# A change to a kernel

A Trainium2 kernel in Tile. Each change is traced through the code before it is run; then its result is given, and at the end why.

## The kernel

This version passes the check below. Parts that the changes do not touch are left out, as marked.

~~~python
from contextlib import ExitStack
import numpy as np
import concourse.bass as bass
import concourse.tile as tile
from concourse import mybir
from concourse._compat import with_exitstack
F32 = mybir.dt.float32
I32 = mybir.dt.int32
AF = mybir.ActivationFunctionType
ALU = mybir.AluOpType
AX = mybir.AxisListType
PSUM = bass.MemoryType.PSUM
DRAM = bass.MemoryType.DRAM
PE = mybir.EngineType.PE
P = 128
W = 256
HEADS = 4
DH = 32
NREL = 23
SCALE = DH ** -0.5
NEG = -1.0e30
NPAIR = 16
XC = 131
XW = 272
DEN_LOW, DEN_HIGH = 1.0e-24, 1.0e36
def host_constants():
    ident = np.eye(P, dtype=np.float32)
    gavg = np.zeros((P, P), np.float32)
    for g in range(P // 4):
        gavg[4 * g : 4 * g + 4, 4 * g : 4 * g + 4] = 0.25
    kb = np.zeros((HEADS, 32, 6, 10), np.float32)
    for c in range(10):
        kb[:, c, :, c] = 1.0
# ... lines 34 to 36 left out
    kb[:, 17, :, :4] = NEG
    flag = np.zeros((2, 4 * NPAIR * 4, 2, 4), np.float32)
    flag[0, :, 0] = 1.0
    flag[1, :, 1] = 1.0
    hot = np.zeros((HEADS, 32, 64), np.float32)
    for key in range(64):
        j, i = divmod(key, 6)
        if key < 60:
            if j < 6:
# ... lines 46 to 48 left out
            hot[:, 12 + i, key] = 1.0
        hot[:, 18, key] = 0.0 if j < 6 else NEG
        hot[:, 19, key] = 0.0 if 4 <= j < 10 else NEG
    keep = np.zeros((HEADS, 32, 2, 2), np.float32)
    for e in range(2):
        keep[:, 6 * e : 6 * e + 6, e, 0] = 1.0
# ... lines 55 to 57 left out
    for ch in range(P):
        sel[:, ch % 8, ch] = 1.0
    return {
        "c_ident": ident,
        "c_sel": sel.reshape(P, P),
        "c_gavg": gavg,
        "c_kb": kb.reshape(P, 60),
        "c_flag": flag.reshape(2, 4 * NPAIR, 32),
        "c_hot": hot.reshape(P, 64),
        "c_keep": keep.reshape(P, 4),
    }
class Norms:
    def __init__(self, nc, glob, small, gavg, ns):
        self.nc, self.glob, self.small, self.gavg, self.ns = nc, glob, small, gavg, ns
    def new(self, name, tag):
        return self.glob.tile([P, self.ns * 4, 6], F32, tag=tag, name=name)
    def chunk(self, st, n, t):
        for c in range(t.shape[1] // 2):
            self.nc.vector.bn_stats(
                st[:, n + c, :], t[:, 2 * c : 2 * c + 2, :].rearrange("p a w -> p (a w)")
            )
    def group(self, st, ps_pool, name):
        nc, glob, small, gavg = self.nc, self.glob, self.small, self.gavg
        mv = small.tile([P, 2], F32, tag="mv", name=f"mv_{name}")
        nc.vector.bn_aggr(mv, st.rearrange("p n k -> p (n k)"))
        pm = ps_pool.tile([P, 512], F32, tag="pj", name=f"pm_{name}")
        nc.tensor.matmul(pm[:, 0:1], gavg, mv[:, 0:1], start=True, stop=True)
        mean = glob.tile([P, 1], F32, tag=f"mean_{name}", name=f"mean_{name}")
        nc.vector.tensor_copy(mean, pm[:, 0:1])
        d = small.tile([P, 1], F32, tag="d", name=f"d_{name}")
        nc.vector.tensor_sub(d, mv[:, 0:1], mean)
        q = small.tile([P, 1], F32, tag="q", name=f"q_{name}")
        nc.vector.tensor_mul(q, d, d)
        nc.vector.tensor_add(q, q, mv[:, 1:2])
        pv = ps_pool.tile([P, 512], F32, tag="pj", name=f"pv_{name}")
        nc.tensor.matmul(pv[:, 0:1], gavg, q, start=True, stop=True)
        v = small.tile([P, 1], F32, tag="v", name=f"v_{name}")
        nc.vector.tensor_scalar(v, pv[:, 0:1], 1e-5, None, ALU.add)
        sd = small.tile([P, 1], F32, tag="sd", name=f"sd_{name}")
        nc.scalar.activation(sd, v, AF.Sqrt)
        r0 = small.tile([P, 1], F32, tag="r0", name=f"r0_{name}")
# ... lines 99 to 102 left out
        rstd = glob.tile([P, 1], F32, tag=f"rstd_{name}", name=f"rstd_{name}")
        nc.vector.reciprocal(rstd, r0)
        return mean, rstd
def attention_fast(tc, io, x1_d, norm, st_x, st_y, tags, ends):
    nc = tc.nc
    x = io["x"]
    NB, _, H, _ = x.shape
    NS = H // 8
    NU = 2 * NB * NS
    with ExitStack() as l0:
        cst = l0.enter_context(tc.tile_pool(name="f_cst", bufs=1))
        ps_pj = l0.enter_context(tc.tile_pool(name="f_pj", bufs=4, space=PSUM))
        ps_s = l0.enter_context(tc.tile_pool(name="f_s", bufs=1, space=PSUM))
        def cload(name, src, shape):
            t = cst.tile(shape, F32, tag=f"f_{name}", name=f"f_{name}")
            nc.sync.dma_start(t, src)
            return t
        wqkvT = cload("wqkvT", io["w_qkvT"], [P, 3 * P])
        woT = cload("woT", io["w_outT"], [P, P])
        hot = cload("hot", io["c_hot"], [P, 64])
        keep = cload("keep", io["c_keep"], [P, 4])
        wq_s = cst.tile([P, P], F32, tag="f_wq_s", name="f_wq_s")
        nc.scalar.mul(wq_s, wqkvT[:, 0:P], SCALE)
        wkT = wqkvT[:, P : 2 * P]
        wvT = wqkvT[:, 2 * P : 3 * P]
        xn = [cst.tile([P, 2, 2, XC, 6], F32, tag=f"f_xn{i}", name=f"f_xn{i}") for i in range(2)]
        kt = [
            [cst.tile([P, 2, XC, 6], F32, tag=f"f_kt{r}{i}", name=f"f_kt{r}{i}") for i in range(2)]
            for r in range(2)
        ]
        vt = cst.tile([P, NPAIR, HEADS, 2, 33], F32, tag="f_vt", name="f_vt")
        sc = [ps_s.tile([P, 512], F32, tag=f"s{h}", name=f"f_s{h}") for h in range(HEADS)]
        xq = cst.tile([P, 4, 4, 4, 2 * NPAIR], F32, tag="f_xq", name="f_xq")
        wb = cst.tile([P, 4, 4, HEADS, 32], F32, tag="f_wb", name="f_wb")
        for i in range(2):
            nc.gpsimd.memset(xn[i], 0.0)
            for r in range(2):
                nc.gpsimd.memset(kt[r][i], 0.0)
        nc.gpsimd.memset(vt, 0.0)
        for c in range(2):
            nc.gpsimd.memset(vt[64 * c : 64 * c + 64, :, :, c, 32:33], 1.0)
        nc.gpsimd.memset(wb, 0.0)
        with ExitStack() as setup:
            sp = setup.enter_context(tc.tile_pool(name="f_setup", bufs=6))
            wq_nat = sp.tile([P, P], F32, tag="wq_nat", name="f_wq_nat", bufs=1)
            nc.sync.dma_start(wq_nat, io["w_q"])
            relT = sp.tile([P, 2 * NREL], F32, tag="relT", name="f_relT", bufs=1)
            nc.sync.dma_start(relT, io["relT"])
            g_rel = sp.tile([P, HEADS, 2 * NREL], F32, tag="g_rel", name="f_g_rel", bufs=1)
            for h in range(HEADS):
                pg = ps_pj.tile([P, 512], F32, tag="pj", name=f"f_pg_{h}")
                nc.tensor.matmul(
                    pg[:, : 2 * NREL], wq_nat[32 * h : 32 * h + 32, :],
                    relT[32 * h : 32 * h + 32, :], start=True, stop=True,
                )
                nc.scalar.mul(g_rel[:, h, :], pg[:, : 2 * NREL], SCALE)
            for t in range(4):
                o = 11 - 2 * t
                nc.scalar.copy(wb[:, t, 0, :, 0:6], g_rel[:, :, o : o + 11 : 2])
                nc.scalar.copy(wb[:, t, 0, :, 6:12], g_rel[:, :, o : o + 11 : 2])
                for t1 in range(1, 4):
                    nc.scalar.copy(wb[:, t, t1, :, 0:12], wb[:, t, 0, :, 0:12])
                o = NREL + 11 - 2 * t
                for t2 in range(4):
                    nc.scalar.copy(wb[:, t2, t, :, 12:18], g_rel[:, :, o : o + 11 : 2])
            for s in range(NS):
                t = sp.tile([P, 8, W], F32, tag="sx", name=f"f_sx_0_{s}")
                nc.sync.dma_start(t, x[0, :, 8 * s : 8 * s + 8, :])
                norm.chunk(st_x[0], 4 * s, t)
        rawp = l0.enter_context(tc.tile_pool(name="f_raw", bufs=4))
        x1p = l0.enter_context(tc.tile_pool(name="f_x1", bufs=2))
        wk = l0.enter_context(tc.tile_pool(name="f_wk", bufs=2))
        raws, norms, qs, cfs, pts, ots, rcs = ({} for _ in range(7))
        def stats_chunk(b, c):
            t = rawp.tile([P, 4, W], F32, tag="sx", name=f"f_sx_{b}_{c}", bufs=2)
            nc.sync.dma_start(t, x[b, :, 4 * c : 4 * c + 4, :])
            norm.chunk(st_x[b], 2 * c, t)
        def load_rows(k):
            b, s = divmod(k, NS)
            t = rawp.tile([P, 10, W], F32, tag="raw", name=f"f_raw_{k}")
            n = min(10, H - 8 * s)
            nc.sync.dma_start(t[:, 0:n, :], x[b, :, 8 * s : 8 * s + n, :])
            raws[k] = t
        def normalise(k):
            b, s = divmod(k, NS)
            if s == 0:
                norms[b] = norm.group(st_x[b], ps_pj, f"x{b}")
                st_y[b] = norm.new(f"st_y{b}", tags[(2 * b + 2) % 3])
                if b + 1 < NB:
                    st_x[b + 1] = norm.new(f"st_x{b + 1}", tags[(2 * b + 1) % 3])
            mean, rstd = norms[b]
            cur, prev = xn[k % 2], xn[(k + 1) % 2]
            cells = cur.rearrange("p r c j i -> p (r c) j i")
            if s == 0:
                nc.gpsimd.memset(cells[:, :, :, 0:1], 0.0)
                lo = 0
            else:
                nc.gpsimd.tensor_copy(
                    cells[:, :, :, 0:2], prev.rearrange("p r c j i -> p (r c) j i")[:, :, :, 4:6]
                )
                lo = 1
            hi = min(10, H - 8 * s) // 2
            rows = raws[k].rearrange("p (i r) (j c) -> p c r j i", r=2, c=2)
            for c in range(2):
                nc.vector.tensor_scalar(
                    cur[:, :, c, 1:129, 1 + lo : 1 + hi], rows[:, c, :, :, lo:hi], mean, rstd,
                    ALU.subtract, ALU.mult,
                )
            if hi < 5:
                nc.gpsimd.memset(cells[:, :, :, 1 + hi : 6], 0.0)
            by_place = cells[:, :, 1:129, 1:5].rearrange("p a (m b) i -> p b i a m", b=4)
            for t2 in range(4):
                nc.gpsimd.tensor_copy(xq[:, t2], by_place[:, t2])
        def keys(u):
            k, r = divmod(u, 2)
            s = k % NS
            cur, prev, xt = kt[r][k % 2], kt[r][(k + 1) % 2], xn[k % 2]
            def part(c, lo, hi):
                n = hi - lo
                pk = ps_pj.tile([P, 512], F32, tag="pj", name=f"f_pk_{u}_{c}_{lo}")
                nc.tensor.matmul(
                    pk[:, : n * P], wkT, xt[:, r, c, 1:129, lo:hi], start=True, stop=True
                )
                nc.scalar.copy(
                    cur[:, c, 1:129, lo:hi], pk[:, : n * P].rearrange("p (j i) -> p j i", i=n)
                )
            if s > 0:
                nc.gpsimd.tensor_copy(cur[:, :, :, 0:2], prev[:, :, :, 4:6])
            parts = [(c, 0, 2) for c in range(2)] if s == 0 else []
            return [lambda p=p: part(*p) for p in parts + [(c, 2, 6) for c in range(2)]]
        def queries(u):
            k, r = divmod(u, 2)
            q = wk.tile([P, 2, 512], F32, tag="q", name=f"f_q_{u}")
            qs[u] = q
            def part(c):
                pq = ps_pj.tile([P, 512], F32, tag="pj", name=f"f_pq_{u}_{c}")
                nc.tensor.matmul(
                    pq, wq_s, xn[k % 2][:, r, c, 1:129, 1:5], start=True, stop=True
                )
                nc.scalar.copy(q[:, c, :], pq)
            return [lambda c=c: part(c) for c in range(2)]
        def coefficients(k, t2):
            if t2 == 0:
                cfs[k] = wk.tile([P, 4, NPAIR, 2, 4, 4], F32, tag="cf", name=f"f_cf_{k}")
            cf = cfs[k].rearrange("p a n e b t -> p e b t (a n)")
            bank = []
            def part(t1):
                if t1 == 0:
                    bank.append(ps_pj.tile([P, 512], F32, tag="pj", name=f"f_pa_{k}_{t2}"))
                pa = bank[0]
                nc.tensor.matmul(
                    pa[:, P * t1 : P * t1 + P], wb[:, t2, t1].rearrange("p h x -> p (h x)"),
                    xq[:, t2, t1].rearrange("p a m -> p (a m)"), start=True, stop=True,
                )
                if t1 == 3:
                    by_e = pa.rearrange("p (t m e) -> p e t m", t=4, e=2)
                    nc.scalar.activation(
                        cf[:, 0, t2], by_e[:, 0], AF.Identity, bias=keep[:, 1:2], scale=keep[:, 0:1]
                    )
                    nc.vector.tensor_scalar(
                        cf[:, 1, t2], by_e[:, 1], keep[:, 2:3], keep[:, 3:4], ALU.mult, ALU.add
                    )
            return [lambda t=t: part(t) for t in range(4)]
        def values(u, j):
            k, r = divmod(u, 2)
            xt = xn[k % 2].rearrange("p r c j i -> p r c (j i)")
            bank = []
            def part(n):
                if n == 0:
                    bank.append(ps_pj.tile([P, 512], F32, tag="pj", name=f"f_pv_{u}_{j}"))
                pv = bank[0]
                for c in range(2):
                    o = 48 * (4 * j + n)
                    nc.tensor.matmul(
                        pv[64 * c : 64 * c + 64, P * n : P * n + P], xt[:, r, c, o : o + 64], wvT,
                        start=True, stop=True,
                    )
                if n == 3:
                    for c in range(2):
                        rows = slice(64 * c, 64 * c + 64)
                        (nc.vector.tensor_copy if c else nc.scalar.copy)(
                            vt[rows, 4 * j : 4 * j + 4, :, c, 0:32],
                            pv[rows].rearrange("p (n h d) -> p n h d", n=4, h=HEADS),
                        )
            return [lambda n=n: part(n) for n in range(4)]
        def biases(u):
            k, r = divmod(u, 2)
            for h in range(HEADS):
                rows = slice(32 * h, 32 * h + 32)
                for c in range(2):
                    nc.tensor.matmul(
                        sc[h][64 * c : 64 * c + 64, :], hot[rows, :],
                        cfs[k].rearrange("p a n e b t -> p a (n e b t)")[rows, 2 * r + c],
                        start=True, stop=False, skip_group_check=True,
                    )
        def scores(u, half):
            k, r = divmod(u, 2)
            keys_k = kt[r][k % 2].rearrange("p c j i -> p c (j i)")
            for n in range(8 * half, 8 * half + 8):
                for h in range(HEADS):
                    rows = slice(32 * h, 32 * h + 32)
                    for c in range(2):
                        nc.tensor.matmul(
                            sc[h][64 * c : 64 * c + 64, 32 * n : 32 * n + 32],
                            keys_k[rows, c, 48 * n : 48 * n + 64], qs[u][rows, c, 32 * n : 32 * n + 32],
                            start=False, stop=n == NPAIR - 1, skip_group_check=True,
                        )
            if half:
                pts[u] = wk.tile([P, HEADS, 512], F32, tag="p", name=f"f_p_{u}", bufs=1)
                for h in range(HEADS):
                    nc.scalar.activation(pts[u][:, h], sc[h], AF.Exp)
        def attend(u):
            p = pts.pop(u)
            on = wk.tile([P, 2, NPAIR, 32], F32, tag="on", name=f"f_on_{u}", bufs=1)
            k, r = divmod(u, 2)
            if r == 0:
                rcs[0] = wk.tile([P, 2, NPAIR, 2, 1], F32, tag="rc", name=f"f_rc_{k}")
            for lo, hi in ((0, 6), (6, 11), (11, NPAIR)):
                bank = ps_pj.tile([P, 512], F32, tag="pj", name=f"f_o_{u}_{lo}")
                po = bank[:, 0 : 66 * (hi - lo)].rearrange("p (n c d) -> p n c d", c=2, d=33)
                for n in range(lo, hi):
                    for h in range(HEADS):
                        nc.tensor.matmul(
                            po[32 * h : 32 * h + 32, n - lo], p[:, h, 32 * n : 32 * n + 32],
                            vt[:, n, h], start=True, stop=True,
                        )
                rc = rcs[0][:, r, lo:hi]
                nc.vector.reciprocal(rc, po[:, :, :, 32:33])
                nc.vector.tensor_tensor(
                    on[:, :, lo:hi].rearrange("p c n d -> p n c d"), po[:, :, :, 0:32],
                    rc.to_broadcast([P, hi - lo, 2, 32]), ALU.mult,
                )
            for c in range(2):
                ot = wk.tile([P, 512], F32, tag=f"ot{c}", name=f"f_ot_{u}_{c}", bufs=1)
                nc.vector.transpose(ot, on[:, c].rearrange("p n d -> p (n d)"))
                ots[u, c] = ot
            if r == 1:
                flat = rcs[0].rearrange("p a b c d -> p (a b c d)")
                ok = wk.tile([P, 4 * NPAIR], F32, tag="ok", name=f"f_ok_{k}")
                nc.vector.tensor_scalar(ok, flat, 1.0 / DEN_HIGH, None, ALU.is_ge)
                nc.vector.scalar_tensor_tensor(ok, flat, 1.0 / DEN_LOW, ok, ALU.is_le, ALU.mult)
                nc.vector.tensor_reduce(ends[:, k : k + 1], ok, AX.X, ALU.min)
        def project(u):
            k, r = divmod(u, 2)
            b, s = divmod(k, NS)
            x1 = x1p.tile([P, 4, W], F32, tag="x1", name=f"f_x1_{u}")
            for c in range(2):
                py = ps_pj.tile([P, 512], F32, tag="pj", name=f"f_py_{u}_{c}")
                nc.tensor.matmul(py, woT, ots.pop((u, c)), start=True, stop=True)
                nc.vector.tensor_tensor(
                    x1[:, :, c:W:2], py.rearrange("p (m t) -> p t m", t=4), raws[k][:, r:8:2, c:W:2],
                    ALU.add,
                )
            nc.gpsimd.dma_start(x1_d[b][s][:, r:8:2, :], x1)
            norm.chunk(st_y[b], 4 * s + 2 * r, x1)
            if r == 1:
                del raws[k]
        def emit(parts):
            for f in parts:
                f()
        load_rows(0)
        load_rows(1)
        with tc.manual_schedule(engines={PE}):
            normalise(0)
            emit(keys(0) + queries(0))
            for t2 in range(4):
                emit(coefficients(0, t2))
            for u in range(NU + 1):
                k, r = divmod(u, 2)
                b, s = divmod(k, NS)
                if u == NU:
                    project(u - 1)
                    break
                more = k + 1 < NB * NS
                if r == 0:
                    if k + 2 < NB * NS:
                        load_rows(k + 2)
                    if more:
                        normalise(k + 1)
                if b + 1 < NB and s + 1 < NS:
                    stats_chunk(b + 1, 2 * s + r)
                    if u < 2:
                        stats_chunk(b + 1, 2 * NS - 2 + u)
                biases(u)
                scores(u, 0)
                for j in range(4):
                    emit(values(u, j))
                scores(u, 1)
                if u + 1 < NU:
                    emit(keys(u + 1))
                if u > 0:
                    project(u - 1)
                attend(u)
                if more:
                    emit(coefficients(k + 1, 2 * r) + coefficients(k + 1, 2 * r + 1))
                if u + 1 < NU:
                    emit(queries(u + 1))
                del qs[u]
def convolutions_fast(tc, io, x1_d, norm, st_y, out):
    nc = tc.nc
    NB, _, H, _ = io["x"].shape
    NS = H // 8
    with ExitStack() as l1:
        cst = l1.enter_context(tc.tile_pool(name="f_l1c", bufs=1))
        rawp = l1.enter_context(tc.tile_pool(name="f_raw1", bufs=4))
        tp = l1.enter_context(tc.tile_pool(name="f_t1", bufs=2))
        wk = l1.enter_context(tc.tile_pool(name="f_wk1", bufs=2))
        ps_pj = l1.enter_context(tc.tile_pool(name="f_ps_pj1", bufs=1, space=PSUM))
        ps_a = l1.enter_context(tc.tile_pool(name="f_ps_a", bufs=2, space=PSUM))
        ps_g = l1.enter_context(tc.tile_pool(name="f_ps_g", bufs=1, space=PSUM))
        ps_b = l1.enter_context(tc.tile_pool(name="f_ps_b", bufs=1, space=PSUM))
        w1 = cst.tile([P, 5, P], F32, tag="w1", name="w1")
        nc.sync.dma_start(w1, io["w1T"])
        w3 = cst.tile([P, 3], F32, tag="w3", name="w3")
        nc.sync.dma_start(w3, io["w3"])
        w4 = cst.tile([P, 3, 32], F32, tag="w4", name="w4")
        nc.sync.dma_start(w4, io["w4g"])
        sel = cst.tile([P, P], F32, tag="sel", name="sel")
        nc.sync.dma_start(sel, io["c_sel"])
        xn = [cst.tile([P, 12, 260], F32, tag=f"xm{i}", name=f"xm{i}") for i in range(2)]
        for i in range(2):
            nc.gpsimd.memset(xn[i], 0.0)
        raws = {}
        def load_rows1(b, s):
            if s == 0:
                pre = rawp.tile([P, 8, W], F32, tag="raw", name=f"raw1_{b}_pre")
                nc.sync.dma_start(pre[:, 5:8, :], x1_d[b][0][:, 0:3, :])
                raws[b, -1] = pre
            t = rawp.tile([P, 8, W], F32, tag="raw", name=f"raw1_{b}_{s}")
            nc.sync.dma_start(t[:, 0:5, :], x1_d[b][s][:, 3:8, :])
            if s + 1 < NS:
                nc.sync.dma_start(t[:, 5:8, :], x1_d[b][s + 1][:, 0:3, :])
            raws[b, s] = t
        def normalise1(b, s, k, mean, rstd):
            cur, prev = xn[k % 2], xn[(k + 1) % 2]
            if s == 0:
                nc.gpsimd.memset(cur[:, 0:1, :], 0.0)
                nc.vector.tensor_scalar(
                    cur[:, 1:4, 2 : 2 + W], raws[b, -1][:, 5:8, :], mean, rstd, ALU.subtract, ALU.mult
                )
            else:
                nc.gpsimd.tensor_copy(cur[:, 0:4, :], prev[:, 8:12, :])
            n = 8 if s + 1 < NS else 5
            nc.vector.tensor_scalar(
                cur[:, 4 : 4 + n, 2 : 2 + W], raws[b, s][:, 0:n, :], mean, rstd, ALU.subtract, ALU.mult
# ... lines 448 to 452 left out
        def start_strip(k):
            b, s = divmod(k, NS)
            if s == 0:
                norms[b] = norm.group(st_y[b], ps_pj, f"y{b}")
            load_rows1(b, s)
            normalise1(b, s, k, *norms[b])
        start_strip(0)
        for k in range(NB * NS):
            b, s = divmod(k, NS)
            xt = xn[k % 2]
            t1 = tp.tile([P, 10, W], F32, tag="t1", name=f"t1_{k}")
            if s == 0:
                nc.gpsimd.memset(t1[:, 0:1, :], 0.0)
                pa = ps_a.tile([P, 512], F32, tag="a", name=f"a_{k}_first")
                for tap in (2, 3, 4):
                    nc.tensor.matmul(
                        pa[:, 0:W], w1[:, tap, :], xt[:, tap - 1, 2 : 2 + W],
                        start=tap == 2, stop=tap == 4,
                    )
                nc.scalar.copy(t1[:, 1, :], pa[:, 0:W])
            else:
                nc.gpsimd.tensor_copy(t1[:, 0:2, :], t1s[k - 1][:, 8:10, :])
            t1s[k] = t1
            if s + 1 == NS:
                nc.gpsimd.memset(t1[:, 9:10, :], 0.0)
            for j in (2, 4, 6, 8):
                n = 1 if j == 8 and s + 1 == NS else 2
                pa = ps_a.tile([P, 512], F32, tag="a", name=f"a_{k}_{j}")
                for tap in range(5):
                    nc.tensor.matmul(
                        pa[:, : n * W], w1[:, tap, :], xt[:, j - 2 + tap : j - 2 + tap + n, 2 : 2 + W],
                        start=tap == 0, stop=tap == 4,
                    )
                nc.scalar.copy(t1[:, j : j + n, :].rearrange("p r w -> p (r w)"), pa[:, : n * W])
            pg = ps_g.tile([P, 512], F32, tag="g", name=f"g_{k}")
            for tap in range(3):
                for j in range(4):
                    nc.tensor.matmul(
                        pg[32 * j : 32 * j + 32, :], w4[:, tap, :],
                        xt[:, 2 * j + 1 : 2 * j + 3, 2 * tap : 2 * tap + W],
                        start=tap == 0, stop=tap == 2,
                    )
            t4 = wk.tile([P, 512], F32, tag="t4", name=f"t4_{k}")
            nc.scalar.copy(t4, pg)
            t3 = wk.tile([P, 8, W], F32, tag="t3", name=f"t3_{k}")
            nc.scalar.activation(t3, t1[:, 0:8, :], AF.Copy, scale=w3[:, 0:1])
# ... lines 499 to 502 left out
            y = wk.tile([P, 8, W], F32, tag="y", name=f"y_{k}")
            for j in range(4):
                pb = ps_b.tile([P, 512], F32, tag=f"b{j}", name=f"b_{k}_{j}")
                nc.tensor.matmul(
                    pb, sel[32 * j : 32 * j + 32, :], t4[32 * j : 32 * j + 32, :], start=True, stop=True
                )
                nc.vector.tensor_tensor(
# ... lines 510 to 515 left out
            del raws[b, s - 1]
            if k + 1 < NB * NS:
                start_strip(k + 1)
def kernel_body(tc, io, out):
    nc = tc.nc
    NB, _, H, _ = io["x"].shape
    NS = H // 8
    with ExitStack() as ctx:
        glob = ctx.enter_context(tc.tile_pool(name="f_glob", bufs=1))
        dram = ctx.enter_context(tc.tile_pool(name="f_dram", bufs=1, space=DRAM))
        small = ctx.enter_context(tc.tile_pool(name="f_small", bufs=4))
        gavg = glob.tile([P, P], F32, tag="f_gavg", name="f_gavg")
        nc.sync.dma_start(gavg, io["c_gavg"])
        x1_d = [
            [dram.tile([P, 8, W], F32, tag=f"f_x1_{b}_{s}", name=f"f_x1_{b}_{s}") for s in range(NS)]
            for b in range(NB)
        ]
        norm = Norms(nc, glob, small, gavg, NS)
        tags = ("f_st0", "f_st1", "f_st2")
        st_x, st_y = {0: norm.new("f_st_x0", tags[0])}, {}
        ends = glob.tile([P, NB * NS], F32, tag="f_ends", name="f_ends")
        attention_fast(tc, io, x1_d, norm, st_x, st_y, tags, ends)
        good = in_range(tc, glob, ends)
        convolutions_fast(tc, io, x1_d, norm, st_y, out)
        count = nc.values_load(good, min_val=0, max_val=P)
    with tc.If(count < P):
        tile_halo_attention_then_conv(tc, io, out)
def in_range(tc, glob, ends):
    nc = tc.nc
    with ExitStack() as ctx:
        sp = ctx.enter_context(tc.tile_pool(name="f_range", bufs=1))
        ps = ctx.enter_context(tc.tile_pool(name="f_range_ps", bufs=1, space=PSUM))
        both = sp.tile([P, 1], F32, tag="both", name="both")
        nc.vector.tensor_reduce(both, ends, AX.X, ALU.min)
        ones = sp.tile([P, 1], F32, tag="ones", name="ones")
        nc.vector.memset(ones, 1.0)
        total = ps.tile([P, 512], F32, tag="total", name="total")
        nc.tensor.matmul(total[0:1, 0:1], both, ones, start=True, stop=True)
        good = glob.tile([1, 1], I32, tag="good", name="good")
        nc.vector.tensor_copy(good, total[0:1, 0:1])
    return good
@with_exitstack
def tile_halo_attention_then_conv(ctx: ExitStack, tc: tile.TileContext, io, out):
    nc = tc.nc
    x = io["x"]
    NB, _, H, _ = x.shape
    NS = H // 8
    glob = ctx.enter_context(tc.tile_pool(name="glob", bufs=1))
    dram = ctx.enter_context(tc.tile_pool(name="dram", bufs=1, space=DRAM))
    small = ctx.enter_context(tc.tile_pool(name="small", bufs=4))
    def load(name, src, shape):
        t = glob.tile(shape, F32, tag=name, name=name)
        nc.sync.dma_start(t, src)
        return t
    ident = load("ident", io["c_ident"], [P, P])
    gavg = load("gavg", io["c_gavg"], [P, P])
    x1_d = [
        [dram.tile([P, 8, W], F32, tag=f"x1_{b}_{s}", name=f"x1_{b}_{s}") for s in range(NS)]
        for b in range(NB)
    ]
    def new_stats(name, tag):
        return glob.tile([P, NS * 4, 6], F32, tag=tag, name=name)
    def chunk_stats(st, n, t):
        for c in range(t.shape[1] // 2):
            nc.vector.bn_stats(st[:, n + c, :], t[:, 2 * c : 2 * c + 2, :].rearrange("p a w -> p (a w)"))
    def group_norm(st, ps_pool, name):
        mv = small.tile([P, 2], F32, tag="mv", name=f"mv_{name}")
        nc.vector.bn_aggr(mv, st.rearrange("p n k -> p (n k)"))
        pm = ps_pool.tile([P, 512], F32, tag="pj", name=f"pm_{name}")
        nc.tensor.matmul(pm[:, 0:1], gavg, mv[:, 0:1], start=True, stop=True)
        mean = glob.tile([P, 1], F32, tag=f"mean_{name}", name=f"mean_{name}")
        nc.vector.tensor_copy(mean, pm[:, 0:1])
        d = small.tile([P, 1], F32, tag="d", name=f"d_{name}")
        nc.vector.tensor_sub(d, mv[:, 0:1], mean)
        q = small.tile([P, 1], F32, tag="q", name=f"q_{name}")
        nc.vector.tensor_mul(q, d, d)
        nc.vector.tensor_add(q, q, mv[:, 1:2])
        pv = ps_pool.tile([P, 512], F32, tag="pj", name=f"pv_{name}")
        nc.tensor.matmul(pv[:, 0:1], gavg, q, start=True, stop=True)
        v = small.tile([P, 1], F32, tag="v", name=f"v_{name}")
        nc.vector.tensor_scalar(v, pv[:, 0:1], 1e-5, None, ALU.add)
        sd = small.tile([P, 1], F32, tag="sd", name=f"sd_{name}")
        nc.scalar.activation(sd, v, AF.Sqrt)
        r0 = small.tile([P, 1], F32, tag="r0", name=f"r0_{name}")
# ... lines 600 to 603 left out
        rstd = glob.tile([P, 1], F32, tag=f"rstd_{name}", name=f"rstd_{name}")
        nc.vector.reciprocal(rstd, r0)
        return mean, rstd
    st_x, st_y = {0: new_stats("st_x0", "st0")}, {}
    with ExitStack() as l0:
        cst = l0.enter_context(tc.tile_pool(name="l0c", bufs=1))
        ps_pj = l0.enter_context(tc.tile_pool(name="ps_pj", bufs=3, space=PSUM))
        ps_s = l0.enter_context(tc.tile_pool(name="ps_s", bufs=2, space=PSUM))
        ps_t = l0.enter_context(tc.tile_pool(name="ps_t", bufs=1, space=PSUM))
        ps_o = l0.enter_context(tc.tile_pool(name="ps_o", bufs=1, space=PSUM))
        def cload(name, src, shape):
            t = cst.tile(shape, F32, tag=name, name=name)
            nc.sync.dma_start(t, src)
            return t
        wqkvT = cload("wqkvT", io["w_qkvT"], [P, 3 * P])
        woT = cload("woT", io["w_outT"], [P, P])
        kb = cload("kb", io["c_kb"], [P, 60])
        wq_s = cst.tile([P, P], F32, tag="wq_s", name="wq_s")
        nc.scalar.mul(wq_s, wqkvT[:, 0:P], SCALE)
        wkT = wqkvT[:, P : 2 * P]
        wvT = wqkvT[:, 2 * P : 3 * P]
        wb = cst.tile([P, 4, 8, HEADS, 32], F32, tag="wb", name="wb")
        xn = [cst.tile([P, 12, XW], F32, tag=f"xn{i}", name=f"xn{i}") for i in range(2)]
        kt = [cst.tile([P, 4, 6, 130], F32, tag=f"kt{i}", name=f"kt{i}") for i in range(2)]
        qbd = [cst.tile([P, NPAIR, HEADS, 4, 8], F32, tag=f"qbd{i}", name=f"qbd{i}") for i in range(2)]
        abd = cst.tile([P, 4, NPAIR, HEADS, 4, 8], F32, tag="abd", name="abd")
        xu = [cst.tile([P, NPAIR, 6, 10], F32, tag=f"xu{i}", name=f"xu{i}") for i in range(2)]
        pt = [cst.tile([P, 8, 64], F32, tag=f"pt{i}", name=f"pt{i}") for i in range(3)]
        vt = [cst.tile([P, 4, HEADS, 33], F32, tag=f"vt{i}", name=f"vt{i}") for i in range(3)]
# ... lines 633 to 644 left out
        setup = ctx.enter_context(ExitStack())
        sp = setup.enter_context(tc.tile_pool(name="setup", bufs=1))
        wq_nat = sp.tile([P, P], F32, tag="wq_nat", name="wq_nat")
        nc.sync.dma_start(wq_nat, io["w_q"])
        relT = sp.tile([P, 2 * NREL], F32, tag="relT", name="relT")
        nc.sync.dma_start(relT, io["relT"])
        g_rel = sp.tile([P, HEADS, 2 * NREL], F32, tag="g_rel", name="g_rel")
        for h in range(HEADS):
            pg = ps_pj.tile([P, 512], F32, tag="pj", name=f"pg_{h}")
# ... lines 654 to 668 left out
        for s in range(NS):
            t = sp.tile([P, 8, W], F32, tag="sx", name=f"sx_0_{s}", bufs=6)
# ... lines 671 to 673 left out
        rawp = l0.enter_context(tc.tile_pool(name="raw", bufs=3))
        x1p = l0.enter_context(tc.tile_pool(name="x1", bufs=3))
        wk = l0.enter_context(tc.tile_pool(name="wk", bufs=2))
        def stats_chunk(b, c):
            t = rawp.tile([P, 4, W], F32, tag="sx", name=f"sx_{b}_{c}", bufs=2)
            nc.sync.dma_start(t, x[b, :, 4 * c : 4 * c + 4, :])
            chunk_stats(st_x[b], 2 * c, t)
        raws = {}
        def load_rows(b, s):
            if s == 0:
                pre = rawp.tile([P, 2, W], F32, tag="pre", name=f"raw_{b}_pre", bufs=1)
                nc.sync.dma_start(pre, x[b, :, 0:2, :])
                raws[b, -1] = pre
            t = rawp.tile([P, 8, W], F32, tag="raw", name=f"raw_{b}_{s}")
            n = min(8, H - 8 * s - 2)
            nc.sync.dma_start(t[:, 0:n, :], x[b, :, 8 * s + 2 : 8 * s + 2 + n, :])
            raws[b, s] = t
        def normalise(b, s, k, mean, rstd):
            cur, prev = xn[k % 2], xn[(k + 1) % 2]
            if s == 0:
                nc.gpsimd.memset(cur[:, 0:2, :], 0.0)
                nc.vector.tensor_scalar(
                    cur[:, 2:4, 2 : 2 + W], raws[b, -1], mean, rstd, ALU.subtract, ALU.mult
                )
            else:
                nc.gpsimd.tensor_copy(cur[:, 0:4, 0:260], prev[:, 8:12, 0:260])
            n = min(8, H - 8 * s - 2)
            nc.vector.tensor_scalar(
                cur[:, 4 : 4 + n, 2 : 2 + W], raws[b, s][:, 0:n, :], mean, rstd, ALU.subtract, ALU.mult
            )
            if n < 8:
                nc.gpsimd.memset(cur[:, 4 + n : 12, :], 0.0)
        def keys(b, s, k):
            cur, prev = kt[k % 2], kt[(k + 1) % 2]
            xt = xn[k % 2]
            if s > 0:
                nc.gpsimd.tensor_copy(cur[:, :, 0:2, :], prev[:, :, 4:6, :])
            for ab in range(4):
                r, c = ab // 2, ab % 2
                for lo, hi in ((0, 2), (2, 6)) if s == 0 else ((2, 6),):
                    n = hi - lo
                    pk = ps_pj.tile([P, 512], F32, tag="pj", name=f"pk_{k}_{ab}_{lo}")
                    nc.tensor.matmul(
                        pk[:, : n * P], wkT, xt[:, 2 * lo + r : 2 * hi : 2, 2 + c : 2 + W : 2],
                        start=True, stop=True,
                    )
                    nc.scalar.copy(
                        cur[:, ab, lo:hi, 1:129], pk[:, : n * P].rearrange("p (r c) -> p r c", c=P)
                    )
        def unfold(k, ab):
            r, c = ab // 2, ab % 2
            xv = xn[k % 2].rearrange("p r (k c) -> p k r c", c=16)
            nc.gpsimd.tensor_copy(xu[ab % 2][:, :, :, 0:8], xv[:, 0:NPAIR, r : r + 11 : 2, c : c + 15 : 2])
            nc.gpsimd.tensor_copy(xu[ab % 2][:, :, :, 8:10], xv[:, 1 : NPAIR + 1, r : r + 11 : 2, c : c + 3 : 2])
        def biases(k):
            xv = xn[k % 2].rearrange("p r (k c) -> p r c k", c=16)
            for t1 in range(4):
                pa = ps_pj.tile([P, 512], F32, tag="pj", name=f"pa_{k}_{t1}")
                for v in range(8):
                    col = 2 + 8 * (v // 4) + 2 * (v % 4)
                    c, k0 = col % 16, col // 16
                    nc.tensor.matmul(
                        pa[:, 64 * v : 64 * v + 64],
                        wb[:, t1, v].rearrange("p h r -> p (h r)"),
                        xv[:, 2 + 2 * t1 : 4 + 2 * t1, c : c + 2, k0 : k0 + NPAIR],
                        start=True, stop=True,
                    )
                for h in range(HEADS):
                    nc.scalar.copy(
                        abd[32 * h : 32 * h + 16, :, :, h, t1, :].rearrange("p k n v -> p (k n) v"),
                        pa[32 * h : 32 * h + 16, :].rearrange("p (v m) -> p m v", v=8),
                    )
        def queries(k, ab):
            r, c = ab // 2, ab % 2
            pq = ps_pj.tile([P, 512], F32, tag="pj", name=f"pq_{k}_{ab}")
            nc.tensor.matmul(
                pq, wq_s, xn[k % 2][:, 2 + r : 10 : 2, 2 + c : 2 + W : 2], start=True, stop=True
            )
            for h in range(HEADS):
                nc.scalar.copy(
                    qbd[ab % 2][32 * h : 32 * h + 32, :, h].rearrange("p n t v -> p t n v"),
                    pq[32 * h : 32 * h + 32, :].rearrange("p (t n v) -> p t n v", t=4, v=8),
                )
        def values(i):
            k, g = divmod(i, 8)
            ab, half = divmod(g, 2)
            pv = ps_pj.tile([P, 512], F32, tag="pj", name=f"pv_{i}")
            for j in range(8):
                r0 = 64 * (j % 2)
                nc.tensor.matmul(
                    pv[r0 : r0 + 60, P * (j // 2) : P * (j // 2) + P],
                    xu[ab % 2][:, 8 * half + j].rearrange("p r c -> p (r c)"), wvT, start=True, stop=True,
                )
            for r0 in (0, 64):
                (nc.vector.tensor_copy if r0 else nc.scalar.copy)(
                    vt[i % 3][r0 : r0 + 60, :, :, 0:32],
                    pv[r0 : r0 + 60, :].rearrange("p (j h d) -> p j h d", j=4, h=HEADS),
                )
        def scores(i):
            k, g = divmod(i, 8)
            ab, half = divmod(g, 2)
            ps = ps_s.tile([P, 8, 64], F32, tag="s", name=f"s_{i}")
            for j in range(8):
                c0 = 8 * (8 * half + j)
                dst = ps[:, j, 0:60]
                nc.tensor.matmul(
                    dst, qbd[ab % 2][:, 8 * half + j].rearrange("p h t v -> p (h t v)"),
                    kt[k % 2][:, ab, :, c0 : c0 + 10], start=True, stop=False,
                )
                nc.tensor.matmul(
                    dst, abd[:, ab, 8 * half + j].rearrange("p h t v -> p (h t v)"), kb,
                    start=False, stop=True,
                )
            mx = wk.tile([P, 8, 1], F32, tag="mx", name=f"mx_{i}")
            nc.vector.tensor_reduce(mx, ps[:, :, 0:60], AX.X, ALU.max)
            p = pt[i % 3]
            nc.vector.tensor_tensor(p[:, :, 0:60], ps[:, :, 0:60], mx.to_broadcast([P, 8, 60]), ALU.subtract)
            nc.scalar.activation(p[:, :, 0:60], p[:, :, 0:60], AF.Exp)
        pts = {}
        def transposes(i):
            p = pt[i % 3]
            pp = ps_t.tile([P, 4, P], F32, tag="t", name=f"t_{i}")
            for j in range(4):
                nc.tensor.transpose(pp[:, j, :], p[:, 2 * j : 2 * j + 2, :].rearrange("p a b -> p (a b)"), ident)
            t = wk.tile([P, 4, P], F32, tag="ptT", name=f"ptT_{i}")
            if i % 2:
                nc.scalar.copy(t, pp)
            else:
                nc.vector.tensor_copy(t, pp)
            pts[i] = t
        po = {}
        def attend(i):
            half = i % 2
            if half == 0:
                for par in range(2):
                    po[par] = ps_o.tile([P, 8, 33], F32, tag=f"o{par}", name=f"o_{i}_{par}")
            t = pts.pop(i)
            v = vt[i % 3]
            for j in range(4):
                for par in range(2):
                    r0 = 64 * par
                    for h in range(HEADS):
                        nc.tensor.matmul(
                            po[par][32 * h : 32 * h + 32, 4 * half + j, :],
                            t[r0 : r0 + 60, j, 32 * h : 32 * h + 32],
                            v[r0 : r0 + 60, j, h, :],
                            start=True, stop=True,
                        )
        ots = {}
        def head_outputs(i):
            on = wk.tile([P, 8, 2, 32], F32, tag="on", name=f"on_{i}", bufs=1)
            for par in range(2):
                rc = wk.tile([P, 8, 1], F32, tag="rc", name=f"rc_{i}_{par}")
                nc.vector.reciprocal(rc, po[par][:, :, 32:33])
                nc.vector.tensor_tensor(
                    on[:, :, par, :], po[par][:, :, 0:32], rc.to_broadcast([P, 8, 32]), ALU.mult
                )
            ot = wk.tile([P, 512], F32, tag="ot", name=f"ot_{i}")
            nc.vector.transpose(ot, on.rearrange("p a b d -> p (a b d)"))
            ots[i] = ot
        x1s = {}
        def project(i, b, s):
            k, g = divmod(i, 8)
            ab = g // 2
            r, c = ab // 2, ab % 2
            if c == 0:
                x1s[0] = x1p.tile([P, 4, W], F32, tag="x1", name=f"x1_{k}_{r}")
            x1 = x1s[0]
            ot = ots.pop(i)
            py = ps_pj.tile([P, 512], F32, tag="pj", name=f"py_{i}")
            nc.tensor.matmul(
                py, woT, ot.rearrange("p (n t q) -> p t n q", n=NPAIR, t=4), start=True, stop=True
            )
            pr = py.rearrange("p (t c) -> p t c", t=4)
            above = raws[b, s - 1] if s == 0 else raws[b, s - 1][:, 6:8, :]
            nc.vector.tensor_tensor(x1[:, 0, c:W:2], pr[:, 0, :], above[:, r, c:W:2], ALU.add)
            nc.vector.tensor_tensor(
                x1[:, 1:4, c:W:2], pr[:, 1:4, :], raws[b, s][:, r:6:2, c:W:2], ALU.add
            )
            if c == 1:
                nc.gpsimd.dma_start(x1_d[b][s][:, r:8:2, :], x1)
                chunk_stats(st_y[b], 4 * s + 2 * r, x1)
            if ab == 3:
                del raws[b, s - 1]
        norms = {}
        def prepare(k):
            b, s = divmod(k, NS)
            if s == 0:
                norms[b] = group_norm(st_x[b], ps_pj, f"x{b}")
                st_y[b] = new_stats(f"st_y{b}", f"st{(2 * b + 2) % 3}")
                if b + 1 < NB:
                    st_x[b + 1] = new_stats(f"st_x{b + 1}", f"st{(2 * b + 1) % 3}")
            normalise(b, s, k, *norms[b])
            keys(b, s, k)
# ... lines 868 to 898 left out
    with ExitStack() as l1:
        cst = l1.enter_context(tc.tile_pool(name="l1c", bufs=1))
        rawp = l1.enter_context(tc.tile_pool(name="raw1", bufs=4))
        tp = l1.enter_context(tc.tile_pool(name="t1", bufs=2))
        wk = l1.enter_context(tc.tile_pool(name="wk1", bufs=2))
        ps_pj = l1.enter_context(tc.tile_pool(name="ps_pj1", bufs=1, space=PSUM))
        ps_a = l1.enter_context(tc.tile_pool(name="ps_a", bufs=3, space=PSUM))
        ps_b = l1.enter_context(tc.tile_pool(name="ps_b", bufs=3, space=PSUM))
        w1 = cst.tile([P, 5, P], F32, tag="w1", name="w1")
        nc.sync.dma_start(w1, io["w1T"])
        w3 = cst.tile([P, 3], F32, tag="w3", name="w3")
        nc.sync.dma_start(w3, io["w3"])
        w4 = cst.tile([P, 3, P], F32, tag="w4", name="w4")
        nc.sync.dma_start(w4, io["w4"])
        xn = [cst.tile([P, 12, 260], F32, tag=f"xm{i}", name=f"xm{i}") for i in range(2)]
# ... lines 914 to 916 left out
        def load_rows1(b, s):
            if s == 0:
                pre = rawp.tile([P, 8, W], F32, tag="raw", name=f"raw1_{b}_pre")
                nc.sync.dma_start(pre[:, 5:8, :], x1_d[b][0][:, 0:3, :])
                raws[b, -1] = pre
            t = rawp.tile([P, 8, W], F32, tag="raw", name=f"raw1_{b}_{s}")
            nc.sync.dma_start(t[:, 0:5, :], x1_d[b][s][:, 3:8, :])
            if s + 1 < NS:
                nc.sync.dma_start(t[:, 5:8, :], x1_d[b][s + 1][:, 0:3, :])
            raws[b, s] = t
# ... lines 927 to 943 left out
        def start_strip(k):
            b, s = divmod(k, NS)
            if s == 0:
                norms[b] = group_norm(st_y[b], ps_pj, f"y{b}")
            load_rows1(b, s)
            normalise1(b, s, k, *norms[b])
        start_strip(0)
        for k in range(NB * NS):
            b, s = divmod(k, NS)
            xt = xn[k % 2]
            t1 = tp.tile([P, 10, W], F32, tag="t1", name=f"t1_{k}")
            if s == 0:
                nc.gpsimd.memset(t1[:, 0:1, :], 0.0)
                pa = ps_a.tile([P, 512], F32, tag="a", name=f"a_{k}_first")
# ... lines 958 to 968 left out
            for j in (2, 4, 6, 8):
                n = 1 if j == 8 and s + 1 == NS else 2
                pa = ps_a.tile([P, 512], F32, tag="a", name=f"a_{k}_{j}")
# ... lines 972 to 977 left out
            t3 = wk.tile([P, 8, W], F32, tag="t3", name=f"t3_{k}")
# ... lines 979 to 983 left out
            y = wk.tile([P, 8, W], F32, tag="y", name=f"y_{k}")
            for j in range(0, 8, 2):
                pb = ps_b.tile([P, 512], F32, tag="b", name=f"b_{k}_{j}")
# ... lines 987 to 1001 left out
def lay_out(inputs):
# ... lines 1003 to 1008 left out
    return {
# ... lines 1010 to 1013 left out
        "relT": c(np.tile(rel, (HEADS, 1))),
        "w1T": c(np.asarray(inputs["L1_conv_w1"])[:, :, :, 0].transpose(1, 2, 0)),
        "w3": c(np.asarray(inputs["L1_conv_w3"])[:, 0, :, 0]),
        "w4": c(np.tile(w4, (1, 1, P // w4.shape[-1]))),
# ... lines 1018 to 1020 left out
def kernel(**inputs):
# ... lines 1022 to 1025 left out
    io = {
        n: nc.dram_tensor(f"in_{n}", a.shape, mybir.dt.from_np(a.dtype), kind="ExternalInput").ap()
        for n, a in arrays.items()
    }
    out = nc.dram_tensor("out", arrays["x"].shape, F32, kind="ExternalOutput").ap()
# ... lines 1031 to 1035 left out
~~~

## The check

Each version is built for the chip and then run in the instruction-level simulator with its race detector on. The run must end, and the outputs must be finite and agree with the reference within bounds. A version can fail by a data race, a semaphore race, a deadlock, NaN or inf, wrong values, a read of memory that it has not written, or a refusal by the build. The simulator fills memory that was never written with NaN and refuses most reads of bytes that still belong to an earlier tile. Tile gives a tile its slot at its first write; tiles of one tag take their slots in the order in which the code first writes them, while other ready work may be reordered; a deadlock over slots is found when the kernel is built.

## Change 1, to the kernel above

~~~diff
--- before.py
+++ after.py
@@ -103,7 +103,7 @@
         rstd = glob.tile([P, 1], F32, tag=f"rstd_{name}", name=f"rstd_{name}")
         nc.vector.reciprocal(rstd, r0)
         return mean, rstd
-def attention_fast(tc, io, x1_d, norm, st_x, st_y, tags, ends):
+def attention_fast(tc, io, x1_d, norm, st_x, st_y, tags, ends, dram):
     nc = tc.nc
     x = io["x"]
     NB, _, H, _ = x.shape
@@ -130,7 +130,13 @@
             [cst.tile([P, 2, XC, 6], F32, tag=f"f_kt{r}{i}", name=f"f_kt{r}{i}") for i in range(2)]
             for r in range(2)
         ]
-        vt = cst.tile([P, NPAIR, HEADS, 2, 33], F32, tag="f_vt", name="f_vt")
+        vt = cst.tile([P, NPAIR, 2, HEADS, 33], F32, tag="f_vt", name="f_vt")
+        vx = [cst.tile([P, 2, 4, HEADS, 33], F32, tag=f"f_vx{i}", name=f"f_vx{i}") for i in range(2)]
+        vx0 = cst.tile([P, 2, 2, HEADS, 33], F32, tag="f_vx0", name="f_vx0")
+        v_d = [
+            [dram.tile([2, XC, 6, HEADS * 33], F32, tag=f"f_v{r}{i}", name=f"f_v{r}{i}") for i in range(2)]
+            for r in range(2)
+        ]
         sc = [ps_s.tile([P, 512], F32, tag=f"s{h}", name=f"f_s{h}") for h in range(HEADS)]
         xq = cst.tile([P, 4, 4, 4, 2 * NPAIR], F32, tag="f_xq", name="f_xq")
         wb = cst.tile([P, 4, 4, HEADS, 32], F32, tag="f_wb", name="f_wb")
@@ -139,10 +145,21 @@
             for r in range(2):
                 nc.gpsimd.memset(kt[r][i], 0.0)
         nc.gpsimd.memset(vt, 0.0)
-        for c in range(2):
-            nc.gpsimd.memset(vt[64 * c : 64 * c + 64, :, :, c, 32:33], 1.0)
+        for i in range(2):
+            nc.gpsimd.memset(vx[i], 1.0)
+        nc.gpsimd.memset(vx0, 1.0)
         nc.gpsimd.memset(wb, 0.0)
         with ExitStack() as setup:
+            pad = setup.enter_context(tc.tile_pool(name="f_pad", bufs=1)).tile(
+                [6, HEADS, 33], F32, tag="f_pad", name="f_pad"
+            )
+            nc.gpsimd.memset(pad, 0.0)
+            nc.gpsimd.memset(pad[:, :, 32:33], 1.0)
+            for r in range(2):
+                for i in range(2):
+                    for c in range(2):
+                        for j in (0, XC - 2, XC - 1):
+                            nc.sync.dma_start(v_d[r][i][c, j], pad.rearrange("p h d -> p (h d)"))
             sp = setup.enter_context(tc.tile_pool(name="f_setup", bufs=6))
             wq_nat = sp.tile([P, P], F32, tag="wq_nat", name="f_wq_nat", bufs=1)
             nc.sync.dma_start(wq_nat, io["w_q"])
@@ -263,28 +280,43 @@
                         cf[:, 1, t2], by_e[:, 1], keep[:, 2:3], keep[:, 3:4], ALU.mult, ALU.add
                     )
             return [lambda t=t: part(t) for t in range(4)]
-        def values(u, j):
+        def values(u):
             k, r = divmod(u, 2)
-            xt = xn[k % 2].rearrange("p r c j i -> p r c (j i)")
-            bank = []
-            def part(n):
-                if n == 0:
-                    bank.append(ps_pj.tile([P, 512], F32, tag="pj", name=f"f_pv_{u}_{j}"))
-                pv = bank[0]
+            s = k % NS
+            parts = [(0, vx0)] if s == 0 else []
+            for lo, t in parts + [(2, vx[u % 2])]:
+                n = 4 if lo else 2
+                banks = [ps_pj.tile([P, 512], F32, tag="pj", name=f"f_pv_{u}_{lo}_{c}") for c in range(2)]
                 for c in range(2):
-                    o = 48 * (4 * j + n)
-                    nc.tensor.matmul(
-                        pv[64 * c : 64 * c + 64, P * n : P * n + P], xt[:, r, c, o : o + 64], wvT,
-                        start=True, stop=True,
-                    )
-                if n == 3:
-                    for c in range(2):
-                        rows = slice(64 * c, 64 * c + 64)
-                        (nc.vector.tensor_copy if c else nc.scalar.copy)(
-                            vt[rows, 4 * j : 4 * j + 4, :, c, 0:32],
-                            pv[rows].rearrange("p (n h d) -> p n h d", n=4, h=HEADS),
+                    for i in range(n):
+                        nc.tensor.matmul(
+                            banks[c][:, P * i : P * i + P], xn[k % 2][:, r, c, 1:129, lo + i], wvT,
+                            start=True, stop=True,
                         )
-            return [lambda n=n: part(n) for n in range(4)]
+                    (nc.scalar.copy if c else nc.vector.tensor_copy)(
+                        t[:, c, :, :, 0:32],
+                        banks[c][:, : n * P].rearrange("p (i h d) -> p i h d", i=n, h=HEADS),
+                    )
+                nc.sync.dma_start(
+                    v_d[r][k % 2][:, 1:129, lo : lo + n].rearrange("c j i x -> j c (i x)"),
+                    t.rearrange("p c i h d -> p c (i h d)"),
+                )
+            if s + 1 < NS:
+                nc.sync.dma_start(
+                    v_d[r][(k + 1) % 2][:, 1:129, 0:2].rearrange("c j i x -> j c (i x)"),
+                    vx[u % 2][:, :, 2:4].rearrange("p c i h d -> p c (i h d)"),
+                )
+        def gather(u):
+            k, r = divmod(u, 2)
+            for c in range(2):
+                flat = v_d[r][k % 2][c].rearrange("j i x -> (j i) x")
+                src = bass.AP(
+                    tensor=flat.tensor, offset=flat.offset,
+                    ap=[[HEADS * 33, 64], [48 * HEADS * 33, NPAIR], [1, HEADS * 33]],
+                )
+                nc.sync.dma_start(
+                    vt[64 * c : 64 * c + 64, :, c].rearrange("p n h d -> p n (h d)"), src
+                )
         def biases(u):
             k, r = divmod(u, 2)
             for h in range(HEADS):
@@ -324,7 +356,7 @@
                     for h in range(HEADS):
                         nc.tensor.matmul(
                             po[32 * h : 32 * h + 32, n - lo], p[:, h, 32 * n : 32 * n + 32],
-                            vt[:, n, h], start=True, stop=True,
+                            vt[:, n, :, h], start=True, stop=True,
                         )
                 rc = rcs[0][:, r, lo:hi]
                 nc.vector.reciprocal(rc, po[:, :, :, 32:33])
@@ -365,6 +397,8 @@
         with tc.manual_schedule(engines={PE}):
             normalise(0)
             emit(keys(0) + queries(0))
+            values(0)
+            gather(0)
             for t2 in range(4):
                 emit(coefficients(0, t2))
             for u in range(NU + 1):
@@ -385,14 +419,16 @@
                         stats_chunk(b + 1, 2 * NS - 2 + u)
                 biases(u)
                 scores(u, 0)
-                for j in range(4):
-                    emit(values(u, j))
+                if u + 1 < NU:
+                    values(u + 1)
                 scores(u, 1)
                 if u + 1 < NU:
                     emit(keys(u + 1))
                 if u > 0:
                     project(u - 1)
                 attend(u)
+                if u + 1 < NU:
+                    gather(u + 1)
                 if more:
                     emit(coefficients(k + 1, 2 * r) + coefficients(k + 1, 2 * r + 1))
                 if u + 1 < NU:
@@ -534,7 +570,7 @@
         tags = ("f_st0", "f_st1", "f_st2")
         st_x, st_y = {0: norm.new("f_st_x0", tags[0])}, {}
         ends = glob.tile([P, NB * NS], F32, tag="f_ends", name="f_ends")
-        attention_fast(tc, io, x1_d, norm, st_x, st_y, tags, ends)
+        attention_fast(tc, io, x1_d, norm, st_x, st_y, tags, ends, dram)
         good = in_range(tc, glob, ends)
         convolutions_fast(tc, io, x1_d, norm, st_y, out)
         count = nc.values_load(good, min_val=0, max_val=P)
~~~

### Trace

1. The diff in order.
- `attention_fast` gains `dram`, and the call in `kernel_body` passes it.
- `vt` becomes `[P, NPAIR, 2, HEADS, 33]`. New SBUF tiles are `vx[0..1]` and `vx0`. New DRAM tiles are `v_d[r][i]`, `[2, XC, 6, 132]`, with tags `f_v{r}{i}`.
- The ones memset on `vt` is replaced by memsets of 1.0 on `vx[i]` and `vx0`.
- A setup tile `pad` is stored to rows j = 0, 129 and 130 of every `v_d`.
- `values(u)` projects a strip row by row into `pj` banks, copies to `vx`/`vx0`, and stores to `v_d`. `gather(u)` loads `vt` from `v_d` through a hand-built access pattern.
- `attend` reads `vt[:, n, :, h]`.
- In the schedule, `values(0)` and `gather(0)` come first; `values(u + 1)` follows `scores(u, 0)`, and `gather(u + 1)` follows `attend(u)`.

2. Is there room in SBUF? Constants: 2848 for weights, `hot`, `keep` and `wq_s`; `xn` 2 × 12576 = 25152; `kt` 4 × 6304 = 25216 after padding; `vt` 16896 as before; `xq` and `wb` 16384. That is 86496. New: `vx` 2 × 4224 = 8448 and `vx0` 2112, giving 97056.
Main-phase pools: raw 40960, sx 8192, x1 8192, q 8192, cf 16384, p 8192, on 4096, ot0/ot1 4096, rc and ok 1024, in all 99328. The sum is 196384 bytes.
Outside are `gavg` 512, about 800 bytes of small tiles and `good`, and 288·NS + 4·NB·NS + 128·NB for statistics, `ends` and means. The Trainium skill's SBUF page leaves about 208 KiB, 212992 bytes. About 15300 remain for the NS terms; NS = 32 with NB = 2 would use 9728, leaving about 5.5 KB. H is not printed, so the exact total cannot be formed. Setup is smaller: six 8192-byte `sx` tiles with a few small ones replace the 99328.

3. Are the new matmuls legal? The stationary operand `xn[k % 2][:, r, c, 1:129, lo + i]` is 128 partitions by 128 columns at step 6. The moving operand `wvT` is 128 by 128, and the output is 128 fp32 columns at `P * i`. With n = 4 the bank is exactly full; with n = 2, 256 columns are used and `[:, : n * P]` reads only those. Each matmul has `start=True, stop=True` and disjoint columns. Clearing the bank's bits therefore cannot spoil a sum, because nothing later accumulates there.

4. Do the copies collide or read early? For c = 0 VectorE reads `banks[0]`; for c = 1 ScalarE reads `banks[1]`. These are separate tiles, hence separate banks. Each copy depends on the matmuls into its own tile. The destination `t[:, c, :, :, 0:32]` is `[P, n, 4, 32]`, matching `p i h d`. Column 32 keeps the 1.0 from the memset.

5. Can the four `pj` slots deadlock? `tile()` is called twice before writing, but slots come at first write: bank 0, then bank 1. PE follows the written order. At u = 0, `values(1)` has s = 0 and takes four slots in turn: two for `lo` = 0, two for `lo` = 2. Each is freed by a copy that waits on its matmuls and on `vx`/`vx0`. The previous `vx` reader is a DMA from an earlier call, which needs no later PE instruction: `v_d`'s old reader is `gather(u - 2)`, whose target `vt` awaits only an earlier `attend`. No cycle forms.

6. Are the inputs of `values(u + 1)` ready? At u = 0 it uses k = 0, `xn[0]`. At u = 1 it uses k = 1, `xn[1]`, written by `normalise(1)` issued at u = 0. At u = 2, `normalise(2)` overwrites `xn[0]`, after `values(1)` was emitted at u = 0. At u = NU - 1 the guard skips the call. Every use is placed between the right writers.

7. Are the `v_d` bytes all written before a gather? Take `gather(0)`: j = 0, 129 and 130 come from `pad`, all six i. For j 1..128, i 0..1 come from `vx0`, since s = 0, and i 2..5 from `vx[0]`. `gather(1)` reads `v_d[1][0]`, filled by `values(1)` in the same way.
A middle strip, k = 1, r = 0, reads `v_d[0][1]`: i 0..1 were stored by `values(0)` through `v_d[r][(k + 1) % 2]` from `vx[...][:, :, 2:4]`. Local rows 2 and 3 are xn rows 4 and 5, which `normalise` copies to rows 0 and 1 of the next strip. The values agree.
At the last strip of an image `s + 1 < NS` fails, and the next image's first strip writes i 0..1 itself. Rows beyond H are zeroed in `cells[:, :, :, 1 + hi : 6]`, so their products are zero.

8. Does the gather stay in bounds? The flat view has 131 × 6 = 786 rows of 132. The largest index is 63 + 48 × 15 = 783, which is j = 130, i = 3, a padded row. `offset=flat.offset` retains the c slice. The destination `[64, 16, 132]` has h step 33 and d step 1, so `(h d)` merges. Its partitions come from dim 0 only, as the Trainium skill's SBUF page requires, and repeated source rows are allowed because only a destination must not repeat.

9. Do the stores match in shape? `c j i x -> j c (i x)` gives `[128, 2, 132n]`; the source `p c (i h d)` gives the same, with SBUF partitions in dim 0. The pad store is `[6, 132]` on both sides. Each run is at least 528 contiguous bytes.

10. What orders DRAM writes, the gather and reuse? The Trainium skill's DMA page says two DMAs on one queue are not ordered without a semaphore wait, so SP issue order closes nothing. `v_d` are Tile tiles and every store names them, so write-to-read dependencies are recorded. The hand-built AP passes `tensor=flat.tensor`, the same handle, so its reads belong to the same tile. Reuse: `values(u)` is emitted in iteration u - 1, and the previous reader of that buffer, `gather(u - 2)`, in iteration u - 3. The early i 0..1 store for strip k + 1 likewise follows the gather of strip k - 1. What remains open is only whether Tile records a hand-built pattern like a sliced one.

11. Is `vt` overwritten while in use? `gather(u + 1)` is emitted after `attend(u)`, whose matmuls read it, and writes only block c on rows 64c..64c+63. The off-diagonal blocks keep the zero memset.

12. Does the arithmetic stay the same? Before, key row q of pair n was flat position 48n + q; the gather reads that position. `vt[:, n, :, h]` is `[P, 2, 33]`, matching `po[..., n - lo]`. Padding keys still have value 0 and a one in column 32, as all 64 rows had before.

13. Are `pad` and the omitted lines a problem? `pad` is memset to 0, then column 32 to 1, before the stores, and its slot is released by their completion. The left-out lines of `normalise1`, `host_constants` and others do not touch the new buffers.

14. Weighing: no failure follows from the printed lines. The riskiest access is the gather through `bass.AP(tensor=flat.tensor, offset=flat.offset, ...)`, closed by its use of the tile's own handle; next is the SBUF margin. The forecast is a pass.

Verdict before the run: it passes the check (chance of passing: 79 in 100).

### Result

The version deadlocked.

~~~text
DeadlockException: Deadlock detected!
Tile f_vx0_159 (needed by I-179, InstMemset from kernel.py::150) is waiting for a slot of tag 'f_vx0' (without tag= or offset=, a tile's tag is its name) of pool 'f_cst' (bufs=1); all of that tag's slots are held by f_vx0_157.
Tile f_raw_4_1732 (needed by I-1733, InstDMACopy from kernel.py::201) is waiting for a slot of tag 'raw' of pool 'f_raw' (bufs=4); all of that tag's slots are held by f_raw_0_470, f_raw_1_472, f_raw_2_582, f_raw_3_1163.
Tile f_pv_1_2_0_680 (needed by I-682, InstMatmult from kernel.py::292) is waiting for a slot of tag 'pj' of pool 'f_pj' (bufs=4); all of that tag's slots are held by f_pv_0_0_0_528, f_pv_0_0_1_529, f_pv_1_0_0_671, f_pv_1_0_1_672.
If the tiles on a line above must be live at the same time, raise bufs= for their tag or give some of them another tag.
  line 1067, in kernel: with tile.TileContext(nc) as tc:
~~~

## Trying a fix

The first line of the message says that `f_vx0_159`, first written by the memset I-179, waits for tag 'f_vx0' of pool 'f_cst' (bufs=1), held by `f_vx0_157`. The new list `vx` forms its tags as `f"f_vx{i}"`, which at i = 0 is the string that the next new line gives `vx0`. `vx[0]` takes the only slot at its memset and stays in use by later `values` calls, while `nc.gpsimd.memset(vx0, 1.0)` precedes those calls. The other lines follow: the copies into `vx0` never run, so `f_pv_0_0_0_528`, `f_pv_0_0_1_529`, `f_pv_1_0_0_671` and `f_pv_1_0_1_672` keep the 'pj' slots, and the raw tiles stay held. Both tiles must live together, so `vx0` needs a tag of its own; bufs=2 would also duplicate storage less plainly.

~~~diff
--- before.py
+++ after.py
@@ -133,5 +133,5 @@
         vt = cst.tile([P, NPAIR, 2, HEADS, 33], F32, tag="f_vt", name="f_vt")
         vx = [cst.tile([P, 2, 4, HEADS, 33], F32, tag=f"f_vx{i}", name=f"f_vx{i}") for i in range(2)]
-        vx0 = cst.tile([P, 2, 2, HEADS, 33], F32, tag="f_vx0", name="f_vx0")
+        vx0 = cst.tile([P, 2, 2, HEADS, 33], F32, tag="f_vtop", name="f_vtop")
         v_d = [
             [dram.tile([2, XC, 6, HEADS * 33], F32, tag=f"f_v{r}{i}", name=f"f_v{r}{i}") for i in range(2)]
~~~

With tag `f_vtop` the memset of `vx0` gets its own slot, its copies can run, and the 'pj' and 'raw' slots come free in turn. The other new tags, `f_vx1`, `f_v{r}{i}` and `f_pad`, coincide with nothing printed. The separate slot costs 2112 bytes, already counted in the trace's total. What may still show is a fault the deadlock hid: the hand-built gather pattern or the ordering of `v_d`. Both read correctly, so a pass is likely. Chance of passing: 84 in 100.

The patched version passed the check.

The run confirms that a separate tag for `vx0` removes the deadlock and that no second fault lay behind it in the check; the patched version was not run on a chip. The patch cures the fault, adds no order and gives up no part of the change, only the 2112 bytes that the trace had already counted. No other printed tag of the change clashes, so no other place needs mending.

## Why change 1 failed

The rule is the language's: tiles of one tag in a pool share its `bufs` slots, whatever Python variables or shapes they have, and a slot comes free only after the last access to the tile that holds it. `f_cst` is a `bufs=1` pool, so every tile in it that lives through the whole phase needs a tag of its own, or a raised `bufs=` for the tag that it shares. Before the change the printed tags of that pool were all distinct, which kept each constant in its own slot.

On a chip. The build stops while the instructions are being ordered, so no program exists and nothing reaches a chip.

The trace in hindsight. Step 5 went wrong: "No cycle forms." It followed the `pj` slots correctly, but assumed that the copies into `vx`/`vx0` could run, looking only at earlier DMA readers. It did not check that `vx0` could receive its slot for the memset. Step 1 listed "New SBUF tiles are `vx[0..1]` and `vx0`" without expanding their tags, and step 2 added 2112 bytes for `vx0` as a slot of its own, which became true only in the patched version.

Steps 5 and 10 also name `gather(u - 2)` as the earlier reader without telling the two stores apart. For the store to `v_d[r][k % 2]`, which repeats every four values of u, it is `gather(u - 4)`, emitted in iteration u - 5. `gather(u - 2)` reads the other parity and is the earlier reader only for the early i 0..1 store to `v_d[r][(k + 1) % 2]`, as step 10's sentence on that store says. The reuse conclusion stands.

Step 14's "no failure follows from the printed lines" is false, since both clashing tags are printed in the diff. The gather that it ranked as the riskiest access passed the check unchanged in the patched version.

To carry over. When a change adds tiles to a `bufs=1` pool, expand every formatted tag and compare it with the literal tags. With one slot, two tiles of one tag deadlock when the second one's first write must come before the first one's last use; with more slots the same holds once more tiles of the tag must be live together than bufs= gives.
